# A change to a kernel

A Trainium2 kernel in raw Bass. Each change is traced through the code before it is run; then its result is given, and at the end why.

## The inputs

From the reference program:

~~~python
kernel_name = 'mk_gnn_ffn_d4_gnn_r16_832aa2'
~~~

The reference program's inputs, by name, type and shape:

~~~text
x: float32 [3125, 256]
src: int32 [50000]
dst: int32 [50000]
edge_type_16: int32 [50000]
edge_weight1: float32 [50000, 1]
L0_gnn_W1_l: float32 [256, 256]
L0_gnn_b1: float32 [256]
L0_gnn_W1_r: float32 [256, 256]
L0_gnn_W2_l: float32 [256, 256]
L0_gnn_b2: float32 [256]
L0_gnn_W2_r: float32 [256, 256]
L0_ffn_gamma: float32 [256]
L0_ffn_beta: float32 [256]
L0_ffn_Wr: float32 [256, 8]
L0_ffn_br: float32 [8]
L0_ffn_W1: float32 [8, 256, 512]
L0_ffn_b1: float32 [8, 512]
L0_ffn_W2: float32 [8, 512, 256]
L0_ffn_b2: float32 [8, 256]
L1_gnn_weight: float32 [8, 256, 256]
L1_gnn_w_comp: float32 [16, 8]
L1_gnn_h_bias: float32 [256]
L1_gnn_loop_weight: float32 [256, 256]
L1_ffn_gate_w: float32 [256, 8]
L1_ffn_gate_b: float32 [8]
L1_ffn_w1: float32 [8, 256, 1024]
L1_ffn_b1: float32 [8, 1024]
L1_ffn_w2: float32 [8, 1024, 256]
L1_ffn_b2: float32 [8, 256]
L2_gnn_W: float32 [256, 256]
L2_gnn_att: float32 [4, 128]
L2_ffn_Wg: float32 [256, 8]
L2_ffn_bg: float32 [8]
L2_ffn_W1: float32 [8, 256, 512]
L2_ffn_b1: float32 [8, 512]
L2_ffn_W2: float32 [8, 512, 256]
L2_ffn_b2: float32 [8, 256]
L3_gnn_W1: float32 [256, 256]
L3_gnn_al1: float32 [4, 64]
L3_gnn_ar1: float32 [4, 64]
L3_gnn_b1: float32 [256]
L3_gnn_W2: float32 [256, 256]
L3_gnn_al2: float32 [4, 64]
L3_gnn_ar2: float32 [4, 64]
L3_gnn_b2: float32 [256]
L3_ffn_sW1: float32 [256, 256]
L3_ffn_sb1: float32 [256]
L3_ffn_sW2: float32 [256, 128]
L3_ffn_sb2: float32 [128]
L3_ffn_sW3: float32 [128, 256]
L3_ffn_sb3: float32 [256]
L3_ffn_eW1: float32 [4, 256, 128]
L3_ffn_eb1: float32 [4, 128]
L3_ffn_eW2: float32 [4, 128, 64]
L3_ffn_eb2: float32 [4, 64]
L3_ffn_eW3: float32 [4, 64, 256]
L3_ffn_eb3: float32 [4, 256]
L3_ffn_gW: float32 [256, 4]
L3_ffn_gb: float32 [4]
~~~

## The kernel

This version passes the check below. Parts that the changes do not touch are left out, as marked.

~~~python
from contextlib import ExitStack
import concourse.bass as bass
from concourse import mybir
F32 = mybir.dt.float32
I32 = mybir.dt.int32
BF16 = mybir.dt.bfloat16
ALU = mybir.AluOpType
ACT = mybir.ActivationFunctionType
AX = mybir.AxisListType.X
P = 128
N = 3125
NT = -(-N // P)
NP = NT * P
TAIL = N - (NT - 1) * P
D = 256
KD = D // P
# ... lines 17 to 22 stand in the diff
NBT = NC // CB
R = 16
NB = 8
HEADS = 4
HC = D // HEADS
TW = D + HEADS
U = 5
NI = NT // U
EPS = 1e-5
FAR = -1.0e30
# ... lines 33 to 39 stand in the diff
        self.nc, self.name, self.landed, self.sems, self.ctx = nc, name, landed, [], ExitStack()
    def sb(self, name, shape, dt=F32):
        return self.ctx.enter_context(self.nc.sbuf_tensor(f"{self.name}_{name}", shape, dt))
    def ps(self, name, shape, dt=F32):
        return self.ctx.enter_context(self.nc.psum_tensor(f"{self.name}_{name}", shape, dt))
    def sem(self, name):
        self.sems.append(self.nc.alloc_semaphore(f"{self.name}_{name}"))
        return self.sems[-1]
    def block(self):
# ... lines 49 to 63 left out
class Own:
    def __init__(self, eng, sem):
        self.eng, self.sem, self.total, self.base, self.n = eng, sem, 0, 0, 0
    def loop(self, i, per):
        self.total += self.n
        self.n, self.base, self.per = 0, self.total + i * per, per
    def end(self, count):
        assert self.n == self.per, (self.n, self.per)
        self.total += count * self.per
        self.base, self.n = self.total, 0
    def count(self, ins):
        ins.then_inc(self.sem, 1)
        self.n += 1
    def wait(self):
        self.eng.wait_ge(self.sem, self.base + self.n)
    def step(self, ins):
        self.count(ins)
        self.wait()
def tile_rows(t):
# ... lines 83 to 90 stand in the diff
        e_typ = st.sb("e_typ", [EP, EC], I32)
# ... lines 92 to 143 stand in the diff
            gp.wait_ge(made, 2)
            gp.affine_select(out=m.ident[:, :], in_=m.ident[:, :], compare_op=ALU.not_equal, fill=1.0, base=0,
                             pattern=[[-1, P]], channel_multiplier=1).then_inc(made, 1)
# ... lines 147 to 225 stand in the diff
            ins.then_inc(windows_wide, 1)
class ProductPlace:
    PARTS = 6
    BY_ACT = 4
    RING = 6
    def __init__(self, nc, m, st):
        self.nc, self.m = nc, m
        self.wide = st.sb("wide", [P, NC])
        self.field = st.sb("field", [EP, BY_PRODUCT, 1 + self.PARTS])
        self.code = st.sb("code", [EP, BY_PRODUCT], I32)
        self.part = st.sb("part", [EP, BY_PRODUCT], BF16)
        self.rest = st.sb("rest", [EP, BY_PRODUCT])
        self.which = st.sb("which", [EP, self.RING, NC], BF16)
        self.lane = st.sb("lane", [EP, self.RING, 1 + self.PARTS, P], BF16)
        self.found = st.sb("found", [P, NC], I32)
# ... lines 241 to 243 left out
        self.bits = st.sb("bits", [P, NC], I32)
        self.apart = st.sb("apart", [P, NC])
        self.apart_in = st.sem("apart_in")
        self.sums = st.ps("sums", [P, 2, 512])
        self.wide_in, self.which_in, self.lane_in, self.parts_in, self.used, self.own = (
            st.sem(n) for n in ("wide_in", "which_in", "lane_in", "parts_in", "used", "own"))
    def count(self, gp):
        gp.iota(self.wide[:, :], pattern=[[1, NC]], base=0, channel_multiplier=0, allow_small_or_imprecise_dtypes=True).then_inc(self.wide_in, 1)
    def spread(self, gp):
        gp.iota(self.apart[:, :].rearrange("p (b k) -> p b k", k=CB), pattern=[[0, NBT], [P, CB]], base=0, channel_multiplier=1,
                allow_small_or_imprecise_dtypes=True).then_inc(self.apart_in, 1)
    def fields(self, v):
        me = self.me = Own(v, self.own)
        record = self.m.rec[:, BY_SCATTER:EC, :]
        field, code, part, rest = self.field, self.code[:, :], self.part[:, :], self.rest[:, :]
        weight = record[:, :, 3].bitcast(F32)
# ... lines 260 to 262 left out
        me.step(v.tensor_scalar(code, code, 8, None, ALU.arith_shift_right))
        me.step(v.tensor_copy(field[:, :, 1], code))
        me.step(v.scalar_tensor_tensor(out=field[:, :, 2], in0=field[:, :, 1], scalar=-256.0, in1=rest, op0=ALU.mult, op1=ALU.add))
# ... lines 266 to 268 left out
        me.step(v.tensor_copy(part, weight))
        me.step(v.tensor_copy(field[:, :, 4], part))
        me.step(v.tensor_tensor(rest, weight, field[:, :, 4], ALU.subtract))
# ... lines 272 to 275 left out
    def vector(self, v, j):
# ... lines 277 to 279 left out
        v.scalar_tensor_tensor(out=self.lane[:, u, 0:own_parts, :], in0=self.m.iota[:, :].unsqueeze(1).broadcast_to([P, own_parts, P]),
                               scalar=self.m.toward[:, 0, j:j + 1], in1=self.field[:, j, 0:own_parts].unsqueeze(2).broadcast_to([P, own_parts, P]),
                               op0=ALU.is_equal, op1=ALU.mult).then_inc(self.lane_in, 1)
        v.tensor_scalar(self.which[:, u, :], self.wide[:, :], self.m.toward[:, 1, j:j + 1], None, ALU.is_equal).then_inc(self.which_in, 1)
    def scalar(self, a, j):
        u = j % self.RING
        a.wait_ge(self.lane_in, j + 1)
        for f in range(1 + self.PARTS - self.BY_ACT, 1 + self.PARTS):
            self.nc.scalar.activation(self.lane[:, u, f, :], self.lane[:, u, 0, :], ACT.Copy, scale=self.field[:, j, f:f + 1]).then_inc(self.parts_in, 1)
    def tensor(self, pe, j):
        u = j % self.RING
        pe.wait_ge(self.which_in, j + 1)
        for f in range(1, 1 + self.PARTS):
            if f > self.PARTS - self.BY_ACT:
                pe.wait_ge(self.parts_in, j * self.BY_ACT + f - (self.PARTS - self.BY_ACT))
# ... lines 295 to 298 left out
        me = self.me
# ... lines 300 to 307 left out
    def merge(self, v, scattered):
        me, slot = self.me, self.m.slot
        v.tensor_tensor(slot[:, :, 3].bitcast(F32), scattered[:, :, 3], self.sums[:, 1, 0:NC], ALU.add)
        me.count(v.tensor_tensor(self.source[:, :], scattered[:, :, 0], self.source[:, :], ALU.add))
        me.count(v.tensor_tensor(self.relation[:, :], scattered[:, :, 1], self.relation[:, :], ALU.add))
        me.step(v.tensor_tensor(self.local[:, :], scattered[:, :, 2], self.local[:, :], ALU.add))
        v.wait_ge(self.apart_in, 1)
        me.count(v.tensor_copy(slot[:, :, 2].bitcast(F32), self.local[:, :]))
        me.step(v.scalar_tensor_tensor(out=self.apart[:, :], in0=self.local[:, :], scalar=0.0, in1=self.apart[:, :], op0=ALU.is_lt, op1=ALU.mult))
        v.tensor_tensor(slot[:, :, 0], self.source[:, :], self.apart[:, :], ALU.add)
        v.tensor_tensor(slot[:, :, 1], self.relation[:, :], self.apart[:, :], ALU.add)
def place_edges(nc, m, name, cleared, table, weight):
    UNIT, RING = 8, 6
    EVERY = BY_PRODUCT // NT
    with Stage(nc, name) as st:
        placed, kept = st.sem("placed"), st.sem("kept")
        sent = [st.sem(f"sent{u}") for u in range(RING)]
        zeros = st.sb("zeros", [NP - N, D])
        scattered = st.sb("scattered", [P, NC, 4])
        zeros_in, clearing = st.sem("zeros_in"), st.sem("clearing")
        normed = Norm(nc, m, st, m.X)
        left = LeftProduct(nc, m, st, weight, table)
        product = ProductPlace(nc, m, st)
        block = st.block()
        @block.scalar
        def _(a):
            normed.scalar(a)
            for j in range(BY_PRODUCT):
                product.scalar(a, j)
                if j % EVERY == 2 and j // EVERY < NT:
                    left.columns(a, j // EVERY)
        @block.tensor
        def _(pe):
            for j in range(BY_PRODUCT):
                product.tensor(pe, j)
                t = j // EVERY
                if t < NT:
                    if j % EVERY == 0:
                        left.turn(pe, t)
                    if j % EVERY == 3:
                        left.product(pe, t)
        @block.sync
        def _(sp):
            left.load(sp)
            sp.wait_ge(zeros_in, 1)
            for k in range(2):
                sp.dma_start(cleared[k * NP + N:(k + 1) * NP, :], zeros[:, :]).then_inc(clearing, 16)
# ... lines 355 to 361 stand in the diff
            for j in range(product.RING):
                product.vector(v, j)
            normed.vector(v)
            v.sem_inc(left.ready, NT)
            v.memset(zeros[:, :], 0.0).then_inc(zeros_in, 1)
            for j in range(product.RING, BY_PRODUCT):
                product.vector(v, j)
                if j % EVERY == 2 and 1 <= j // EVERY <= NT:
                    left.vector(v, j // EVERY - 1)
            product.decode(v)
            v.wait_ge(kept, 16)
            product.merge(v, scattered)
        @block.gpsimd
        def _(gp):
            product.count(gp)
            for k in range(BY_SCATTER):
# ... lines 378 to 380 left out
                gp.indirect_dma_start(out=m.slots, out_offset=bass.IndirectOffsetOnAxis(ap=m.place[:, k:k + 1], axis=0),
                                      in_=m.rec[:, k, :], in_offset=None).then_inc(sent[u], 16)
            product.spread(gp)
            for u in range(RING):
                gp.wait_ge(sent[u], 16 * sum(1 for k in range(BY_SCATTER) if k // UNIT % RING == u))
            gp.sem_inc(placed)
class Norm:
    def __init__(self, nc, m, st, source, table=None, scale_shift=None):
# ... lines 389 to 395 left out
        self.own, self.known, self.rooted, self.done, self.stored, self.loaded = (
            st.sem(n) for n in ("norm_own", "known", "rooted", "done", "table_stored", "loaded"))
    def vector(self, v):
        m, source, mv, inv, gb, scale_shift = self.m, self.source, self.mv, self.inv, self.gb, self.scale_shift
        me = Own(v, self.own)
# ... lines 401 to 407 left out
        v.sem_inc(self.known)
# ... lines 409 to 425 left out
        v.sem_inc(self.done)
    def scalar(self, a):
        a.wait_ge(self.known, 1)
        self.nc.scalar.activation(self.std[:, :], self.mv[:, :, 1], ACT.Sqrt, bias=self.eps[:, 0:1]).then_inc(self.rooted, 1)
    def sync(self, sp):
# ... lines 431 to 433 left out
        if self.table is not None:
            sp.wait_ge(self.done, 1)
            sp.dma_start(self.table.rearrange("(t p) d -> p t d", p=P), self.m.XN[:, :, :]).then_inc(self.stored, 16)
# ... lines 437 to 440 left out
        block = st.block()
        @block.vector
        def _(v):
            parts.vector(v)
        @block.scalar
        def _(a):
            parts.scalar(a)
        @block.sync
        def _(sp):
            parts.sync(sp)
# ... lines 451 to 453 left out
class ChunkSort:
# ... lines 455 to 467 left out
        self.keyed, self.keys_in, self.less_in, self.ranked, self.perm_in, self.sorted, self.kept = (
            st.sem(n) for n in ("sort_keyed", "sort_keys_in", "sort_less_in", "sort_ranked", "sort_perm_in", "sort_sorted", "sort_kept"))
        self.flat_in = st.sem("sort_flat_in")
        self.stored = [st.sem(f"sort_stored{u}") for u in range(2)]
        self.count = NC // (2 * QUAD)
# ... lines 473 to 477 left out
    def prepare(self, v, me):
# ... lines 479 to 486 left out
        v.sem_inc(self.keyed)
    def vector(self, v, c):
        i, step = c // self.STEPS, c % self.STEPS
# ... lines 490 to 504 left out
    def tensor(self, pe, c, hot):
        i, step = c // self.STEPS, c % self.STEPS
# ... lines 507 to 515 left out
        if step == 3:
            pe.wait_ge(self.less_in, i + 1)
            if i:
                pe.wait_ge(self.kept, i)
# ... lines 520 to 528 left out
    def scalar(self, a, c):
        m, nc = self.m, self.nc
        i, step = c // self.STEPS, c % self.STEPS
        if step == 7:
# ... lines 533 to 539 left out
            nc.scalar.copy(self.flat[:, i % 2, :], self.colds[:, :, :].rearrange("p j n -> p (j n)")).then_inc(self.kept, 1)
    def sync(self, sp):
        m = self.m
        for i in range(self.count):
            at = self.chunk(i)
            b, q = at // CB, at % CB
            sp.wait_ge(self.kept, i + 1)
# ... lines 547 to 549 left out
class RootProduct:
    STEPS = 16
    def __init__(self, nc, m, st, weight, bias):
        self.nc, self.m, self.weight, self.bias = nc, m, weight, bias
# ... lines 554 to 558 left out
        self.loaded, self.turned_in, self.cols_in, self.total_in, self.kept = (
            st.sem(n) for n in ("root_loaded", "root_turned_in", "root_cols_in", "root_total_in", "root_kept"))
    def load(self, dma):
        dma.dma_start(self.w[:, :, :], self.weight.rearrange("(k p) n -> p k n", p=P)).then_inc(self.loaded, 16)
        dma.dma_start(self.b[:, :], row(self.bias)).then_inc(self.loaded, 16)
    def tensor(self, pe, c):
        t, step = c // self.STEPS, c % self.STEPS
# ... lines 566 to 583 left out
        t, step = c // self.STEPS, c % self.STEPS
# ... lines 585 to 596 left out
        self.nc, self.m, self.weight, self.table = nc, m, weight, table
# ... lines 598 to 601 left out
        self.loaded, self.ready, self.turned_in, self.cols_in, self.total_in, self.made, self.stored = (
            st.sem(n) for n in ("left_loaded", "left_ready", "left_turned_in", "left_cols_in", "left_total_in", "left_made", "left_stored"))
# ... lines 604 to 641 left out
def over_edges(nc, m, name, table, column, weighted=False, parity=None, counting=False, root=None):
    width = D if weighted else TW
    RING, HALF = 2 * CB, CB
    BANKS = 3
    AHEAD = HALF
    with Stage(nc, name, landed=True) as st:
        got = st.sb("got", [P, RING, TW])
        hot = st.sb("hot", [P, RING, P])
# ... lines 650 to 653 left out
        own, hot_in, summed, added, ones_in = (st.sem(n) for n in ("own", "hot_in", "summed", "added", "ones_in"))
        sort = ChunkSort(nc, m, st, parity) if parity is not None else None
        product = RootProduct(nc, m, st, root[0], root[1])
        block = st.block()
        @block.scalar
        def _(a):
            for c in range(NC):
                if sort:
                    sort.scalar(a, c)
                product.scalar(a, c)
        @block.sync
        def _(sp):
            product.load(sp)
            if sort:
                sort.sync(sp)
        @block.gpsimd
        def _(gp):
            gp.wait_ge(ones_in, 1)
            with gp.Fori(0, NC // RING) as i:
                for h in range(2):
                    gp.wait_ge(index_in, i * 2 + h + 1)
                    gp.sem_inc(turn)
                    for r in range(h * HALF, (h + 1) * HALF):
                        gp.indirect_dma_start(out=got[:, r, 0:D], out_offset=None, in_=table,
                                              in_offset=bass.IndirectOffsetOnAxis(ap=index[:, r:r + 1], axis=0)
                                              ).then_inc(rows_in[r], 16)
        @block.vector
        def _(v):
            me = Own(v, own)
            registers = [v.alloc_register(f"{name}_window{j}") for j in range(AHEAD)]
            def make_hot(c):
                if sort and c >= RING and sort.done_with(c - RING):
                    v.wait_ge(sort.sorted, sort.done_with(c - RING))
                place = m.slot[:, c, 2:3].bitcast(F32)
# ... lines 688 to 702 left out
            for c in range(NC):
                if c % AHEAD == 0:
                    v.load(registers, m.window[0:1, c:c + AHEAD])
                    windows = [v.snap(r, min_val=0, max_val=NT - 1) for r in registers]
# ... lines 707 to 720 left out
        def _(pe):
            for c in range(NC):
                pe.wait_ge(hot_in, c + 1)
                pe.wait_ge(rows_in[c % RING], (c // RING + 1) * 16)
                if c >= BANKS:
                    pe.wait_ge(added, c - BANKS + 1)
                nc.tensor.matmul(agg[:, c % BANKS, 0:width], hot[:, c % RING, :], got[:, c % RING, 0:width], start=True, stop=True).then_inc(summed, 1)
                if sort:
                    sort.tensor(pe, c, lambda k: hot[:, k % RING, :])
                product.tensor(pe, c)
def edge_masks(nc, m, name):
    ROWS = CB * HEADS
    with Stage(nc, name) as st:
        spread = st.ps("spread", [ROWS, 2, 4, P])
# ... lines 735 to 739 left out
        copies, own, spread_in, rows_in, differ_in, back_in, ends_in = (
            st.sem(n) for n in ("copies", "own", "spread_in", "rows_in", "differ_in", "back_in", "ends_in"))
        block = st.block()
# ... lines 743 to 803 left out
def sage_between(nc, m, name, weight, table):
    with Stage(nc, name) as st:
        inverse, summed = st.sb("inverse", [P, NT]), st.sb("summed", [P, 2, D])
        own, summed_in = st.sem("own"), st.sem("summed_in")
        left = LeftProduct(nc, m, st, weight, table)
        block = st.block()
        @block.sync
        def _(sp):
            left.load(sp)
            left.store(sp)
        @block.tensor
        def _(pe):
            left.tensor(pe)
        @block.scalar
        def _(a):
            for t in range(NT + 1):
                if t < NT:
                    a.wait_ge(summed_in, t + 1)
                    nc.scalar.activation(m.XN[:, t, :], summed[:, t % 2, :], ACT.Relu).then_inc(left.ready, 1)
                if t:
                    left.columns(a, t - 1)
# ... lines 825 to 839 left out
def sage_end(nc, m, name):
    with Stage(nc, name) as st:
        inverse, summed = st.sb("inverse", [P, NT]), st.sb("summed", [P, NT, D])
        own, summed_in, done = st.sem("own"), st.sem("summed_in"), st.sem("done")
        block = st.block()
# ... lines 845 to 856 left out
def relations_end(nc, m, name):
    with Stage(nc, name) as st:
        summed = st.sb("summed", [P, NT, D])
        summed_in, done = st.sem("summed_in"), st.sem("done")
        block = st.block()
        @block.vector
        def _(v):
            for t in range(NT + 1):
                if t < NT:
                    v.tensor_tensor(summed[:, t, :], m.AGG[:, t, 0:D], m.XN[:, t, :], ALU.add).then_inc(summed_in, 1)
                if t:
                    v.wait_ge(summed_in, t)
                    v.scalar_tensor_tensor(out=m.X[:, t - 1, :], in0=summed[:, t - 1, :], scalar=0.0, in1=m.X[:, t - 1, :],
                                           op0=ALU.max, op1=ALU.add).then_inc(done, 1)
            v.wait_ge(done, NT)
class NormRows:
    def __init__(self, nc, m, st, source, scale_shift=None):
# ... lines 874 to 892 left out
    def root(self, a, g):
        part = slice(g * U, (g + 1) * U)
        a.wait_ge(self.known, g + 1)
        self.nc.scalar.activation(self.std[:, part], self.mv[:, part, 1], ACT.Sqrt, bias=self.eps[:, 0:1],
                                  scale=1.0 + EPS if self.scale_shift else 1.0).then_inc(self.rooted, 1)
    def rows(self, v, me, g):
        part = slice(g * U, (g + 1) * U)
# ... lines 900 to 910 left out
    def scale(self, a, t):
# ... lines 912 to 918 left out
    def __init__(self, nc, m, st, w, width, bias=None, XT=None):
        self.nc, self.m, self.w, self.width, self.bias, self.XT = nc, m, w, width, bias, XT
# ... lines 921 to 952 left out
    def __init__(self, nc, m, st, weight, bias, width, XT=None):
        self.nc, self.m, self.weight, self.bias, self.width, self.XT = nc, m, weight, bias, width, XT
# ... lines 955 to 961 left out
        self.loaded, self.turned_in, self.cols_in, self.wide_in, self.lines_in, self.back_in = (
            st.sem(n) for n in ("loaded", "turned_in", "cols_in", "wide_in", "lines_in", "back_in"))
# ... lines 964 to 1012 left out
def normed_logits(nc, m, name, weight, bias, width, scale_shift=None, XT=None, table=None):
    with Stage(nc, name) as st:
        normed = NormRows(nc, m, st, m.X, scale_shift)
        logits = TurnedLogits(nc, m, st, weight, bias, width, XT)
        own, stored = st.sem("own"), st.sem("stored")
        block = st.block()
        @block.sync
        def _(sp):
            normed.load(sp)
            logits.load(sp)
            if table is not None:
                for g in range(NI):
                    sp.wait_ge(normed.ready, (g + 1) * U)
                    sp.dma_start(table[g * U * P:(g + 1) * U * P, :].rearrange("(t p) d -> p t d", p=P), m.XN[:, g * U:(g + 1) * U, :]).then_inc(stored, 16)
                sp.wait_ge(stored, 16 * NI)
        @block.vector
        def _(v):
            me = Own(v, own)
            normed.start(v, me)
            for g in range(NI + 1):
                if g < NI:
                    normed.statistics(v, me, g)
                if g:
                    normed.rows(v, me, g - 1)
            logits.keep(v)
# ... lines 1038 to 1056 left out
            def _(gp):
                normed.shift(gp)
# ... lines 1059 to 1080 left out
def gates(nc, m, name, experts, kind, weights, biases):
    with Stage(nc, name) as st:
        shape = [P, NT, experts]
        iota = st.sb("iota", [P, experts])
# ... lines 1085 to 1087 left out
        own, counted, asked, raised = (st.sem(n) for n in ("own", "counted", "asked", "raised"))
        columns = BiasColumns(nc, m, st, biases)
        block = st.block()
        asks = [0]
        @block.sync
        def _(sp):
            columns.load(sp)
            weights.begin(sp)
        @block.tensor
        def _(pe):
            columns.turn(pe)
        @block.gpsimd
        def _(gp):
            gp.iota(iota[:, :], pattern=[[1, experts]], base=0, channel_multiplier=0,
                    allow_small_or_imprecise_dtypes=True).then_inc(counted, 1)
        @block.vector
        def _(v):
            me = Own(v, own)
            def spread(ap):
# ... lines 1107 to 1158 left out
        self.loaded, self.turned_in = st.sem("bias_loaded"), st.sem("bias_turned_in")
    def load(self, sp):
        for kept, (rows, _) in zip(self.rows, self.groups):
# ... lines 1162 to 1165 left out
        for kept, (rows, _) in zip(self.rows, self.groups):
# ... lines 1167 to 1176 left out
class Mixing:
# ... lines 1178 to 1180 left out
        self.base = m.XN[:, 0:NB * KD, :].rearrange("p (b k) d -> p b k d", k=KD)
        self.mix = st.sb("mix", [P, R * NB])
        self.sum = st.sb("mix_sum", [P, KD, D])
        self.own, self.loaded = st.sem("mix_own"), st.sem("mix_loaded")
# ... lines 1185 to 1190 left out
    def part(self, v, me, r, half):
# ... lines 1192 to 1198 left out
def relations(nc, m, name, table, made, factors):
    PAIRS = R // 2
    BANKS, RING = 4, 3
    K = len(factors)
    with Stage(nc, name) as st:
# ... lines 1204 to 1210 left out
        own, used, turned_in, cols_in, total_in, by_act, by_dve = (
            st.sem(n) for n in ("own", "used", "turned_in", "cols_in", "total_in", "by_act", "by_dve"))
        got_in, stored = [st.sem(f"got_in{u}") for u in range(2)], [st.sem(f"stored{r}") for r in range(RING)]
        block = st.block()
# ... lines 1215 to 1318 left out
        self.EX, _, self.H = w1.shape
        self.w2 = m.buffer(held, name + "_w2", [P, self.EX, self.H // P, D])
        self.b2 = m.buffer(held, name + "_b2", [P, self.EX, D])
        self.loaded = nc.alloc_semaphore(name + "_loaded")
# ... lines 1323 to 1334 left out
        self.EX, _, self.H = w1.shape
# ... lines 1336 to 1338 left out
        self.loaded = [nc.alloc_semaphore(f"{name}_loaded{u}") for u in range(2)]
# ... lines 1340 to 1351 left out
class SlotSource:
    def __init__(self, nc, m, st, choices, columns, scaled=False):
# ... lines 1354 to 1356 left out
        self.seat_i, self.lane_i = st.sb("seat_i", [P, choices, NT], I32), st.sb("lane_i", [P, choices, NT], I32)
# ... lines 1358 to 1361 left out
        self.filled = st.sb("filled", [P, choices, NT, self.kinds, columns])
        self.value = st.sb("value", [P, choices, NT])
        self.nobody = st.sb("nobody", [P, columns])
        self.late, self.first = st.sb("late", [P, columns]), st.sb("first", [P, columns])
# ... lines 1366 to 1370 left out
    def count(self, gp):
        for out, pattern, base in ((self.value[:, :, :].rearrange("p k t -> p (k t)"), [[P, self.choices * NT]], 1),
                                   (self.nobody[:, :], [[P, self.columns]], 2 * NP + 1)):
            gp.iota(out, pattern=pattern, base=base, channel_multiplier=1, allow_small_or_imprecise_dtypes=True).then_inc(self.numbers, 1)
    def vector(self, v, me):
# ... lines 1376 to 1382 left out
        for n in range(self.choices * NI):
            k, part = n // NI, slice(n % NI * U, (n % NI + 1) * U)
# ... lines 1385 to 1410 left out
        me.step(v.scalar_tensor_tensor(out=self.first[:, :], in0=row_of, scalar=0.0, in1=self.nobody[:, :], op0=ALU.is_equal, op1=ALU.mult))
        me.step(v.tensor_tensor(self.late[:, :], row_of, self.late[:, :], ALU.add))
        me.count(v.scalar_tensor_tensor(out=m.TO[:, :], in0=row_of, scalar=-1.0, in1=self.first[:, :], op0=ALU.add, op1=ALU.add))
# ... lines 1414 to 1421 left out
        hot, ahead, excl = (st.sb(n, shape) for n in ("hot", "ahead", "excl"))
        zeros = st.sb("zeros", [P, NT])
        iota_e, node = st.sb("iota_e", [P, EX]), st.sb("node", [P, NT])
        pos, expert, kept, lost, rowf, spare = (st.sb(n, [P, NT]) for n in ("pos", "expert", "kept", "lost", "rowf", "spare"))
        sums = st.ps("sums", [P, 2, 512])
        own, counted, asked, summed = (st.sem(n) for n in ("own", "counted", "asked", "summed"))
        slots = SlotSource(nc, m, st, 1, EX * room // P, scaled=True)
        block = st.block()
        @block.gpsimd
        def _(gp):
            gp.iota(iota_e[:, :], pattern=[[1, EX]], base=0, channel_multiplier=0,
                    allow_small_or_imprecise_dtypes=True).then_inc(counted, 1)
            gp.iota(node[:, :], pattern=[[P, NT]], base=0, channel_multiplier=1,
                    allow_small_or_imprecise_dtypes=True).then_inc(counted, 1)
            slots.count(gp)
        @block.tensor
        def _(pe):
            pe.wait_ge(asked, 1)
            nc.tensor.matmul(sums[:, 0, 0:NT * EX], m.earlier[:, :], hot[:, :, :].rearrange("p t e -> p (t e)"), start=True, stop=True)
            nc.tensor.matmul(sums[:, 1, 0:NT * EX], m.ones[:, :], hot[:, :, :].rearrange("p t e -> p (t e)"), start=True, stop=True).then_inc(summed, 1)
            slots.tensor(pe)
# ... lines 1443 to 1475 left out
    count, H = weights.EX, weights.H
# ... lines 1477 to 1492 left out
        done, turned_in, cols_in, hid_in, act_in, out_in, out_taken, outs_in, own = (
            st.sem(n) for n in ("done", "turned_in", "cols_in", "hid_in", "act_in", "out_in", "out_taken", "outs_in", "own"))
        block = st.block()
        @block.sync
        def _(sp):
            for e in range(B, count):
                sp.wait_ge(done, e - B + 1)
                weights.load(sp, e)
# ... lines 1501 to 1604 left out
        block = st.block()
# ... lines 1606 to 1612 left out
        def _(sp):
            load(sp, 0)
        @block.scalar
        def _(a):
            load(a, 1)
        @block.vector
        def _(v):
            for n, (k, g) in enumerate(order):
                v.wait_ge(got_in[n], 16)
                if k:
                    v.wait_ge(used, (g * K + k) * U)
                for t in range(g * U, (g + 1) * U):
                    v.scalar_tensor_tensor(out=m.X[:, t, :], in0=got[:, k, t, :], scalar=factors[k][:, t:t + 1], in1=m.X[:, t, :],
                                           op0=ALU.mult, op1=ALU.add).then_inc(used, 1)
class Spread:
    def __init__(self, st, vectors, kind="spread"):
        self.vectors = vectors
        self.tile = st.sb(kind, [P, len(vectors), D])
        self.loaded = st.sem(kind + "_in")
# ... lines 1632 to 1641 left out
def attention_terms(nc, m, name, source, weight, transposed, to_source, to_destination, table, also=None):
# ... lines 1643 to 1649 left out
        spread = Spread(st, [to_source, to_destination])
        product = TileProduct(nc, m, st, w, FULL)
        own, raw_in, turned_over, weights_in, made, stored, also_out, given, also_made = (
            st.sem(n) for n in ("own", "raw_in", "turned_over", "weights_in", "made", "stored", "also_out", "given", "also_made"))
# ... lines 1654 to 1657 left out
        block = st.block()
# ... lines 1659 to 1675 left out
            def _(gp):
                shift.wait(gp)
                for t in range(NT):
                    gp.tensor_tensor(shifted[:, t, :], also[0][:, t, :], shift.tile[:, 0, :], ALU.add).then_inc(also_made, 1)
# ... lines 1680 to 1740 left out
def attention_over_edges(nc, m, name, table):
    HW = HC + 1
    RQ, BANKS = 4, 4
    RING = 3 * CB
    ROWS = CB * HEADS
    PARTS = 3
# ... lines 1747 to 1801 left out
        def _(sp):
            for b in range(NBT):
                if b >= 2:
                    sp.wait_ge(found_in, b - 1)
                sp.dma_start(cold[:, b % 2, :, :].rearrange("p k n -> p (k n)"), m.cold[b * P:(b + 1) * P, :]).then_inc(cold_in[b % 2], 16)
# ... lines 1807 to 2083 left out
        def _(sp):
            if residual is not None:
                for g in range(NI):
                    sp.dma_start(residual[:, g * U:(g + 1) * U, :],
                                 aside[g * U * P:(g + 1) * U * P, :].rearrange("(t p) d -> p t d", p=P)).then_inc(residual_in[g], 16)
            if spread:
                spread.load(sp)
# ... lines 2091 to 2145 left out
            def _(gp):
                for g in range(NI):
                    gp.wait_ge(joined, g + 1)
                    for t in range((g + 1) * U - BY_POOL, (g + 1) * U):
                        gp.tensor_tensor(out[:, t, :], out[:, t, :], value[:, t, :], ALU.add)
# ... lines 2151 to 2223 left out
        def _(sp):
            for i in range(NI):
                sp.wait_ge(out_taken, (i + 1) * J * U)
                if i + 1 < NI:
                    sp.dma_start(out_rows[i * U * P:(i + 1) * U * P, :].rearrange("(t p) d -> p t d", p=P), m.X[:, i * U:(i + 1) * U, :]).then_inc(stored, 16)
                else:
                    sp.dma_start(out_rows[i * U * P:(NT - 1) * P, :].rearrange("(t p) d -> p t d", p=P), m.X[:, i * U:NT - 1, :]).then_inc(stored, 16)
                    sp.dma_start(out_rows[(NT - 1) * P:N, :], m.X[0:TAIL, NT - 1, :]).then_inc(stored, 16)
            sp.wait_ge(stored, 16 * (NI + 1))
        @block.gpsimd
        def _(gp):
            weights.wait(gp)
            for t in range(NT):
                gp.tensor_tensor(m.X[:, t, :], m.X[:, t, :], weights.b3[:, :], ALU.add).then_inc(biased, 1)
# ... lines 2238 to 2323 left out
def place_pairs(nc, m, name, chunks, room):
    EX = 8
    NEVER = 1.0e6
    DEEP = -(-NP // room)
# ... lines 2328 to 2342 left out
        def _(gp):
            for out, step, count, per_partition in ((node, P, NT, 1), (starts, room, DEEP, 0), (number, 1, chunks, 0)):
                gp.iota(out[:, :], pattern=[[step, count]], base=0, channel_multiplier=per_partition,
                        allow_small_or_imprecise_dtypes=True).then_inc(counted, 1)
            slots.count(gp)
        @block.tensor
        def _(pe):
            pe.wait_ge(asked, 1)
            nc.tensor.matmul(sums[:, 0, 0:NT * EX], m.earlier[:, :], hot[:, :, :].rearrange("p t e -> p (t e)"), start=True, stop=True)
            nc.tensor.matmul(sums[:, 1, 0:NT * EX], m.ones[:, :], hot[:, :, :].rearrange("p t e -> p (t e)"), start=True, stop=True).then_inc(summed, 1)
            slots.tensor(pe)
# ... lines 2354 to 2426 left out
        def _(sp):
            for c in range(chunks):
                e = sp.value_load(m.EXPERT[0:1, c:c + 1], min_val=0, max_val=EX - 1)
                if c >= WB:
                    sp.wait_ge(hid_in, c - WB + 1)
                sp.dma_start(w1s[:, c % WB, :, :], weights.w1[bass.ds(e, 1)].rearrange("a (k p) h -> p (a k) h", p=P)).then_inc(w1_in[c % WB], 16)
                if mixing and c == WB - 1:
                    mixing.load(sp)
# ... lines 2435 to 2541 left out
        def sb(name, shape, dt=F32):
            return ctx.enter_context(nc.sbuf_tensor(name, shape, dt))
# ... lines 2544 to 2694 left out
~~~

## The check

Each version is built for the chip and then run in the instruction-level simulator with its race detector on. The run must end, and the outputs must be finite and agree with the reference within bounds. A version can fail by a data race, a semaphore race, a deadlock, NaN or inf, wrong values, a read of memory that it has not written, or a refusal by the build. The simulator fills memory that was never written with NaN and refuses most reads of bytes that still belong to an earlier tile.

## Change 1, to the kernel above

~~~diff
--- before.py
+++ after.py
@@ -17,6 +17,7 @@
 E = 50000
 EP, EC = P, -(-E // P)
 LASTC = E - (EP - 1) * EC
+ROW = 512
 PADS = EP * EC - E
 CB = 16
 NC = -(-((E - NT) // P + NT) // (2 * CB)) * 2 * CB
@@ -33,7 +34,7 @@
 FLT_MAX = 3.4028234663852886e38
 BY_PRODUCT = 192
 BY_SCATTER = EC - BY_PRODUCT
-assert PADS < LASTC and NT % U == 0 and CB * P <= N
+assert PADS < LASTC and NC <= ROW and NT % U == 0 and CB * P <= N
 class Stage:
     left = []
     def __init__(self, nc, name, landed=False):
@@ -83,8 +84,11 @@
     return bass.ds(t * P, P)
 def row(ap):
     return ap.rearrange("(a n) -> a n", a=1)
+BY_VECTOR = 9
+PART = 4
+assert (NT - BY_VECTOR) % PART == 0
 def setup(nc, m, x, src, dst, etype, weight):
-    m.slots = nc.dram_tensor("slots", (NC * P + P, 4), I32).ap()
+    m.slots = nc.dram_tensor("slots", (P * ROW + P, 4), I32).ap()
     with Stage(nc, "sort") as st:
         e_src = st.sb("e_src", [EP, EC], I32)
         e_dst = st.sb("e_dst", [EP, EC], I32)
@@ -92,52 +96,62 @@
         e_wgt = st.sb("e_wgt", [EP, EC])
         win_i = st.sb("win_i", [EP, EC], I32)
         loc_i = st.sb("loc_i", [EP, EC], I32)
+        lane_i = st.sb("lane_i", [EP, EC], I32)
         srcf = st.sb("srcf", [EP, EC])
         typf = st.sb("typf", [EP, EC])
         winf = st.sb("winf", [EP, EC])
-        locf = st.sb("locf", [EP, EC])
-        relr = st.sb("relr", [EP, EC])
         rec, place = m.rec, m.place
-        spare = st.sb("spare", [EP, EC])
+        spare = st.sb("spare", [EP, EC], I32)
         hot = st.sb("hot", [EP, EC, NT])
         rank = st.sb("rank", [EP, EC, NT])
         zeros = st.sb("zeros", [EP, EC])
-        count = st.sb("count", [P, NT])
-        iota_w = st.sb("iota_w", [P, NT])
+        iota_w, minus_w = st.sb("iota_w", [P, NT]), st.sb("minus_w", [P, NT])
+        spread = m.XN[:, :, :].rearrange("p t d -> p (t d)")
+        off = spread[0:EP, 0:2 * EC * PART].rearrange("p (u c w) -> p u c w", u=2, w=PART)
         iota_c = st.sb("iota_c", [P, 4])
         below = st.sb("below", [P, 4, NT])
         win_c = st.sb("win_c", [P, 4])
         wide_win = st.ps("wide_win", [P, 512])
-        windows_made, windows_wide = st.sem("windows_made"), st.sem("windows_wide")
+        windows_made, windows_wide, windows_kept = st.sem("windows_made"), st.sem("windows_wide"), st.sem("windows_kept")
         filled = st.sb("filled", [P, NT])
         filled_i = st.sb("filled_i", [P, NT], I32)
         groups = st.sb("groups", [P, NT])
         upto = st.sb("upto", [P, NT])
         base = st.sb("base", [P, NT])
         placef = st.sb("placef", [EP, EC])
-        empty = st.sb("empty", [P, NC, 4], I32)
+        empty = spread[:, 2 * EC * PART:2 * EC * PART + NC * 4].bitcast(I32).rearrange("p (c w) -> p c w", w=4)
         sums = st.ps("sums", [P, 2, 512])
-        x_zero, x_in, edges_in, blank = st.sem("x_zero"), st.sem("x_in"), st.sem("edges_in"), st.sem("blank")
-        made, iotas, own = st.sem("made"), st.sem("iotas"), st.sem("own")
+        x_zero, x_in, blank = st.sem("x_zero"), st.sem("x_in"), st.sem("blank")
+        dst_in, src_in, typ_in, wgt_in = (st.sem(n) for n in ("dst_in", "src_in", "typ_in", "wgt_in"))
+        made, iotas, spare_made, own, act_own = (st.sem(n) for n in ("made", "iotas", "spare_made", "own", "act_own"))
+        windows_known, hot_in, zeros_in, cast_in, local_in = (st.sem(n) for n in ("windows_known", "hot_in", "zeros_in", "cast_in", "local_in"))
+        minus_in, off_in = st.sem("minus_in"), st.sem("off_in")
         counted, summed, empty_made, empty_out = st.sem("counted"), st.sem("summed"), st.sem("empty_made"), st.sem("empty_out")
         block = st.block()
+        PARTS = (NT - BY_VECTOR) // PART
+        def windows(part):
+            return slice(BY_VECTOR + part * PART, BY_VECTOR + (part + 1) * PART)
         @block.sync
         def _(sp):
-            sp.wait_ge(blank, 4)
             most, full = EP - 16, (EP - 1) * EC
-            for tile, array in ((e_dst, dst), (e_src, src), (e_typ, etype), (e_wgt, weight.rearrange("e a -> (e a)"))):
-                sp.dma_start(tile[0:most, :], array[0:most * EC].rearrange("(p c) -> p c", c=EC)).then_inc(edges_in, 16)
-                sp.dma_start(tile[most:EP - 1, :], array[most * EC:full].rearrange("(p c) -> p c", c=EC)).then_inc(edges_in, 16)
-                sp.dma_start(tile[EP - 1:EP, 0:LASTC], array[full:E].rearrange("(p c) -> p c", c=LASTC)).then_inc(edges_in, 16)
+            for n, (tile, array, loaded) in enumerate(((e_dst, dst, dst_in), (e_src, src, src_in), (e_typ, etype, typ_in),
+                                                       (e_wgt, weight.rearrange("e a -> (e a)"), wgt_in))):
+                sp.wait_ge(blank, n + 1)
+                sp.dma_start(tile[0:most, :], array[0:most * EC].rearrange("(p c) -> p c", c=EC)).then_inc(loaded, 16)
+                sp.dma_start(tile[most:EP - 1, :], array[most * EC:full].rearrange("(p c) -> p c", c=EC)).then_inc(loaded, 16)
+                sp.dma_start(tile[EP - 1:EP, 0:LASTC], array[full:E].rearrange("(p c) -> p c", c=LASTC)).then_inc(loaded, 16)
             sp.wait_ge(x_zero, 1)
             sp.dma_start(m.X[:, 0:NT - 1, :], x[0:(NT - 1) * P, :].rearrange("(t p) d -> p t d", p=P)).then_inc(x_in, 16)
             sp.dma_start(m.X[0:TAIL, NT - 1, :], x[(NT - 1) * P:N, :]).then_inc(x_in, 16)
             sp.wait_ge(empty_made, 2)
-            sp.dma_start(m.slots[0:NC * P, :].rearrange("(p c) w -> p (c w)", p=P), empty[:, :, :].rearrange("p c w -> p (c w)")).then_inc(empty_out, 16)
+            sp.dma_start(m.slots[0:P * ROW, :].rearrange("(p c) w -> p c w", p=P)[:, 0:NC, :], empty[:, :, :]).then_inc(empty_out, 16)
             sp.wait_ge(x_in, 32)
             sp.wait_ge(empty_out, 16)
         @block.gpsimd
         def _(gp):
+            gp.iota(iota_w[:, :], pattern=[[1, NT]], base=0, channel_multiplier=0, allow_small_or_imprecise_dtypes=True).then_inc(iotas, 1)
+            gp.iota(minus_w[:, :], pattern=[[-1, NT]], base=0, channel_multiplier=0, allow_small_or_imprecise_dtypes=True).then_inc(minus_in, 1)
+            gp.memset(zeros[:, :], 0.0).then_inc(zeros_in, 1)
             gp.memset(m.X[:, NT - 1, :], 0.0).then_inc(x_zero, 1)
             gp.memset(m.ident[:, :], 0.0).then_inc(made, 1)
             gp.memset(m.earlier[:, :], 1.0).then_inc(made, 1)
@@ -147,79 +161,99 @@
             gp.affine_select(out=m.earlier[:, :], in_=m.earlier[:, :], compare_op=ALU.is_gt, fill=0.0, base=0,
                              pattern=[[1, P]], channel_multiplier=-1).then_inc(made, 1)
             gp.memset(m.ones[:, :], 1.0).then_inc(made, 1)
-            for out, pattern, mult in ((m.iota[:, :], [[1, P]], 0), (iota_w[:, :], [[1, NT]], 0),
-                                       (iota_c[:, :], [[P, 4]], 1), (m.number[:, :], [[1, 1]], 1)):
+            for out, pattern, mult in ((iota_c[:, :], [[P, 4]], 1), (m.iota[:, :], [[1, P]], 0), (m.number[:, :], [[1, 1]], 1)):
                 gp.iota(out, pattern=pattern, base=0, channel_multiplier=mult,
                         allow_small_or_imprecise_dtypes=True).then_inc(iotas, 1)
-            gp.iota(spare[:, :], pattern=[[1, EC]], base=NC * P - E, channel_multiplier=EC,
-                    allow_small_or_imprecise_dtypes=True).then_inc(iotas, 1)
+            gp.iota(spare[:, :], pattern=[[1, EC]], base=P * ROW - E, channel_multiplier=EC).then_inc(spare_made, 1)
+            gp.memset(empty[:, :, :], 0).then_inc(empty_made, 1)
+            gp.wait_ge(empty_made, 1)
+            gp.memset(empty[:, :, 2:3].bitcast(F32), -1.0).then_inc(empty_made, 1)
+        @block.scalar
+        def _(a):
+            a.wait_ge(minus_in, 1)
+            a.wait_ge(windows_known, 1)
+            for part in range(PARTS):
+                if part >= 2:
+                    a.wait_ge(hot_in, part - 1)
+                for j in range(PART):
+                    w = BY_VECTOR + part * PART + j
+                    ins = nc.scalar.activation(off[:, part % 2, :, j], winf[:, :], ACT.Abs, bias=minus_w[0:EP, w:w + 1])
+                ins.then_inc(off_in, 1)
+                a.wait_ge(off_in, part + 1)
+                nc.scalar.activation(hot[:, :, windows(part)], off[:, part % 2, :, :], ACT.Relu, scale=-1.0, bias=1.0).then_inc(hot_in, 1)
+            a.wait_ge(src_in, 48)
+            nc.scalar.copy(srcf[:, :], e_src[:, :]).then_inc(cast_in, 1)
+            nc.scalar.copy(rec[:, :, 0].bitcast(F32), e_src[:, :])
+            a.wait_ge(typ_in, 48)
+            nc.scalar.copy(typf[:, :], e_typ[:, :]).then_inc(cast_in, 1)
+            a.wait_ge(local_in, 1)
+            nc.scalar.copy(rec[:, :, 2].bitcast(F32), loc_i[:, :])
+            a.wait_ge(wgt_in, 48)
+            nc.scalar.copy(rec[:, :, 3].bitcast(F32), e_wgt[:, :])
+            a.wait_ge(windows_wide, 1)
+            nc.scalar.copy(m.winb[:, :], wide_win[:, 0:NC]).then_inc(act_own, 1)
+            a.wait_ge(act_own, 1)
+            nc.scalar.copy(m.window[:, :], m.winb[0:1, :]).then_inc(windows_kept, 1)
         @block.vector
         def _(v):
             me = Own(v, own)
-            v.memset(e_dst[:, :], NT * P).then_inc(blank, 1)
-            v.memset(e_src[:, :], 0).then_inc(blank, 1)
-            v.memset(e_typ[:, :], 0).then_inc(blank, 1)
-            v.memset(e_wgt[:, :], 0.0).then_inc(blank, 1)
-            me.step(v.memset(empty[:, :, :], 0))
-            v.memset(empty[:, :, 2:3].bitcast(F32), -1.0).then_inc(empty_made, 1)
-            v.memset(zeros[:, :], 0.0).then_inc(empty_made, 1)
-            me.step(v.memset(count[:, :], 0.0))
-            v.wait_ge(edges_in, 192)
-            v.wait_ge(empty_made, 2)
+            late = slice(EP - 32, EP)
+            v.memset(e_dst[late, LASTC:EC], NT * P).then_inc(blank, 1)
+            v.memset(e_src[late, LASTC:EC], 0).then_inc(blank, 1)
+            v.memset(e_typ[late, LASTC:EC], 0).then_inc(blank, 1)
+            v.memset(e_wgt[late, LASTC:EC], 0.0).then_inc(blank, 1)
+            me.step(v.memset(filled[:, :], 0.0))
+            v.wait_ge(dst_in, 48)
             me.step(v.tensor_scalar(win_i[:, :], e_dst[:, :], 7, None, ALU.arith_shift_right))
-            me.step(v.tensor_scalar(loc_i[:, :], e_dst[:, :], P - 1, None, ALU.bitwise_and))
             me.step(v.tensor_copy(winf[:, :], win_i[:, :]))
-            me.step(v.tensor_copy(locf[:, :], loc_i[:, :]))
-            me.step(v.tensor_copy(srcf[:, :], e_src[:, :]))
-            me.step(v.tensor_copy(typf[:, :], e_typ[:, :]))
-            me.step(v.scalar_tensor_tensor(out=relr[:, :], in0=srcf[:, :], scalar=float(R), in1=typf[:, :], op0=ALU.mult, op1=ALU.add))
-            me.step(v.tensor_copy(rec[:, :, 0].bitcast(F32), srcf[:, :]))
-            me.step(v.tensor_copy(rec[:, :, 1].bitcast(F32), relr[:, :]))
-            me.step(v.tensor_copy(rec[:, :, 2].bitcast(F32), locf[:, :]))
-            me.step(v.tensor_copy(rec[:, :, 3].bitcast(F32), e_wgt[:, :]))
-            v.wait_ge(iotas, 5)
-            me.step(v.tensor_tensor(hot[:, :, :], winf[:, :].unsqueeze(2).broadcast_to([EP, EC, NT]),
-                                    iota_w[0:EP, :].unsqueeze(1).broadcast_to([EP, EC, NT]), ALU.is_equal))
-            v.tensor_reduce(count[0:EP, :], hot[:, :, :].rearrange("p c w -> p w c"), AX, ALU.add).then_inc(counted, 1)
+            v.sem_inc(windows_known)
+            v.wait_ge(iotas, 1)
+            me.step(v.tensor_tensor(hot[:, :, 0:BY_VECTOR], winf[:, :].unsqueeze(2).broadcast_to([EP, EC, BY_VECTOR]),
+                                    iota_w[0:EP, 0:BY_VECTOR].unsqueeze(1).broadcast_to([EP, EC, BY_VECTOR]), ALU.is_equal))
+            v.wait_ge(zeros_in, 1)
+            v.tensor_scalar(loc_i[:, :], e_dst[:, :], P - 1, None, ALU.bitwise_and).then_inc(local_in, 1)
+            for w in range(NT):
+                if w >= BY_VECTOR and (w - BY_VECTOR) % PART == 0:
+                    v.wait_ge(hot_in, (w - BY_VECTOR) // PART + 1)
+                ins = v.tensor_tensor_scan(rank[:, :, w], hot[:, :, w], zeros[:, :], 0.0, ALU.add, ALU.add)
+            ins.then_inc(counted, 1)
+            v.wait_ge(cast_in, 2)
+            v.scalar_tensor_tensor(out=rec[:, :, 1].bitcast(F32), in0=srcf[:, :], scalar=float(R), in1=typf[:, :], op0=ALU.mult, op1=ALU.add)
+            v.wait_ge(counted, 1)
             v.wait_ge(summed, 1)
-            me.step(v.tensor_scalar(filled[:, :], sums[:, 1, 0:NT], float(P - 1), None, ALU.add))
-            me.step(v.tensor_copy(filled_i[:, :], filled[:, :]))
+            me.step(v.tensor_scalar(base[:, :], sums[:, 1, 0:NT], float(P - 1), None, ALU.add))
+            me.step(v.tensor_copy(filled_i[:, :], base[:, :]))
             me.step(v.tensor_scalar(filled_i[:, :], filled_i[:, :], 7, None, ALU.arith_shift_right))
             me.step(v.tensor_copy(groups[:, :], filled_i[:, :]))
-            me.step(v.memset(filled[:, :], 0.0))
             me.step(v.tensor_tensor_scan(upto[:, :], groups[:, :], filled[:, :], 0.0, ALU.add, ALU.add))
             me.step(v.tensor_tensor(groups[:, :], upto[:, :], groups[:, :], ALU.subtract))
             me.step(v.scalar_tensor_tensor(out=base[:, :], in0=groups[:, :], scalar=float(P), in1=sums[:, 0, 0:NT], op0=ALU.mult, op1=ALU.add))
             me.step(v.tensor_scalar(base[:, :], base[:, :], -1.0, None, ALU.add))
             for w in range(NT):
-                ins = v.tensor_tensor_scan(rank[:, :, w], hot[:, :, w], zeros[:, :], base[0:EP, w:w + 1], ALU.add, ALU.add)
-            me.step(ins)
-            me.step(v.tensor_tensor(rank[:, :, :], rank[:, :, :], hot[:, :, :], ALU.mult))
-            me.step(v.tensor_reduce(placef[:, :], rank[:, :, :], AX, ALU.add))
-            me.step(v.tensor_copy(place[:, :], placef[:, :]))
-            me.step(v.tensor_scalar(win_i[:, :], place[:, :], 7, None, ALU.arith_shift_right))
-            me.step(v.tensor_scalar(loc_i[:, :], place[:, :], P - 1, None, ALU.bitwise_and))
-            me.step(v.tensor_copy(winf[:, :], win_i[:, :]))
-            me.step(v.tensor_copy(locf[:, :], loc_i[:, :]))
-            me.step(v.scalar_tensor_tensor(out=placef[:, :], in0=locf[:, :], scalar=float(NC), in1=winf[:, :], op0=ALU.mult, op1=ALU.add))
-            me.step(v.tensor_copy(m.toward[:, 0, :], locf[:, BY_SCATTER:EC]))
-            me.step(v.scalar_tensor_tensor(out=spare[:, :], in0=spare[:, :], scalar=float(NC * P), in1=spare[:, :], op0=ALU.is_ge, op1=ALU.mult))
-            me.step(v.tensor_tensor(placef[:, :], placef[:, :], spare[:, :], ALU.add))
-            me.step(v.tensor_tensor(m.toward[:, 1, :], winf[:, BY_SCATTER:EC], spare[:, BY_SCATTER:EC], ALU.add))
-            me.step(v.tensor_copy(place[:, :], placef[:, :]))
+                ins = v.scalar_tensor_tensor(out=rank[:, :, w], in0=rank[:, :, w], scalar=base[0:EP, w:w + 1], in1=hot[:, :, w], op0=ALU.add, op1=ALU.mult)
+            me.count(ins)
+            v.wait_ge(iotas, 4)
             me.step(v.tensor_tensor(below[:, :, :], upto[:, :].unsqueeze(1).broadcast_to([P, 4, NT]),
                                     iota_c[:, :].unsqueeze(2).broadcast_to([P, 4, NT]), ALU.is_le))
             me.step(v.tensor_reduce(win_c[:, :], below[:, :, :], AX, ALU.add))
             v.tensor_scalar(win_c[:, :], win_c[:, :], float(NT - 1), None, ALU.min).then_inc(windows_made, 1)
-            v.wait_ge(windows_wide, 1)
-            me.step(v.tensor_copy(m.winb[:, :], wide_win[:, 0:NC]))
-            me.step(v.tensor_copy(m.window[:, :], m.winb[0:1, :]))
+            me.step(v.tensor_reduce(placef[:, :], rank[:, :, :], AX, ALU.add))
+            me.step(v.tensor_copy(place[:, :], placef[:, :]))
+            me.count(v.tensor_scalar(win_i[:, :], place[:, :], 7, None, ALU.arith_shift_right))
+            me.step(v.tensor_scalar(lane_i[:, :], place[:, :], P - 1, None, ALU.bitwise_and))
+            v.wait_ge(spare_made, 1)
+            me.count(v.tensor_copy(m.toward[:, 0, :], lane_i[:, BY_SCATTER:EC]))
+            me.count(v.scalar_tensor_tensor(out=spare[:, :], in0=spare[:, :], scalar=float(P * ROW), in1=spare[:, :], op0=ALU.is_ge, op1=ALU.mult))
+            me.step(v.scalar_tensor_tensor(out=place[:, :], in0=lane_i[:, :], scalar=float(ROW), in1=win_i[:, :], op0=ALU.mult, op1=ALU.add))
+            me.count(v.tensor_tensor(m.toward[:, 1, :], win_i[:, BY_SCATTER:EC], spare[:, BY_SCATTER:EC], ALU.add))
+            me.step(v.tensor_tensor(place[:, :], place[:, :], spare[:, :], ALU.add))
+            v.wait_ge(windows_kept, 1)
         @block.tensor
         def _(pe):
             pe.wait_ge(made, 5)
             pe.wait_ge(counted, 1)
-            nc.tensor.matmul(sums[:, 0, 0:NT], m.earlier[:, :], count[:, :], start=True, stop=True)
-            nc.tensor.matmul(sums[:, 1, 0:NT], m.ones[:, :], count[:, :], start=True, stop=True).then_inc(summed, 1)
+            nc.tensor.matmul(sums[:, 0, 0:NT], m.earlier[:, :], rank[:, EC - 1, :], start=True, stop=True)
+            nc.tensor.matmul(sums[:, 1, 0:NT], m.ones[:, :], rank[:, EC - 1, :], start=True, stop=True).then_inc(summed, 1)
             pe.wait_ge(windows_made, 1)
             for j in range(4):
                 ins = nc.tensor.transpose(wide_win[:, j * P:(j + 1) * P], win_c[:, j:j + 1].broadcast_to([P, P]), m.ident[:, :])
@@ -355,7 +389,7 @@
             sp.wait_ge(clearing, 32)
             left.store(sp)
             sp.wait_ge(placed, 1)
-            sp.dma_start(scattered[:, :, :], m.slots[0:NC * P, :].rearrange("(p c) w -> p c w", p=P).bitcast(F32)).then_inc(kept, 16)
+            sp.dma_start(scattered[:, :, :], m.slots[0:P * ROW, :].rearrange("(p c) w -> p c w", p=P)[:, 0:NC, :].bitcast(F32)).then_inc(kept, 16)
         @block.vector
         def _(v):
             product.fields(v)
~~~

### Trace

1. The hunks in order:
 - Constants: `ROW = 512`, an assert `NC <= ROW`, `BY_VECTOR = 9`, `PART = 4`.
 - `m.slots` grows to P*ROW+P rows.
 - Setup buffers: `lane_i`, `minus_w` and `off` are new, `spare` becomes I32, `locf`, `relr` and `count` go, `off` and `empty` are views of `m.XN`. `edges_in` is split in four, and about ten semaphores are new.
 - sync: one load semaphore per array; the blank layout has pitch ROW.
 - gpsimd: takes `iota_w`, `minus_w`, `zeros`, `empty` and the I32 `spare`.
 - scalar: a new stream (16 windows of `hot`, casts, `rec` columns 0, 2, 3, `winb`, `window`).
 - vector: narrow blanks, scans from 0.0 before the matmul, base added later, integer place.
 - tensor: reads `rank[:, EC - 1, :]`.
 - place_edges: reads back with pitch ROW.

2. Constants. N=3125 gives NT=25. EC=391, LASTC=50000-127*391=343, PADS=48. (49975//128)+25=415, which rounds up to NC=416, and 416 <= 512. (25-9)%4=0, so PARTS=4. BY_SCATTER=199. Both asserts hold.

3. Blanks and loads. `late` is partitions 96..127, columns 343..390. Only row 127 lacks data there; rows 96..126 are overwritten by the loads. Can a load land before its blank? `sp.wait_ge(blank, n + 1)` precedes each array's three loads, and the blanks come from Vector in the order dst, src, typ, wgt, a strict FIFO. Start partition 96 with 32 partitions is one quadrant. Each array has its own semaphore, and 3*16=48 is awaited in full, so no partial count is used. Row 127's other columns come from the third DMA. Every byte is written.

4. The `m.XN` views. `off` takes floats 0..3127 (2*391*4) and `empty` takes 3128..4791 (416*4). XN has 25*256=6400 per partition, so they fit and are disjoint. Could `rec`, `place` or `toward` share XN? In place_edges those are read while the norm produces XN, so they must be separate. XN's own allocation line is left out. The last reader of `empty` is awaited by `sp.wait_ge(empty_out, 16)`, and the last reader of `off` precedes the scalar increment of `windows_kept`. Nothing leaks into the next stage.

5. GpSimd. `empty` is cleared, `empty_made` 1 is awaited, column 2 gets -1.0, and 2 is reached; sync waits for 2. `iotas` reaches 1 with `iota_w`, then 2, 3, 4 with `iota_c`, `m.iota`, `number`. Vector waits 1 before using `iota_w` and 4 before `iota_c`. `minus_w` has `minus_in`, `zeros` has `zeros_in`, `spare` has `spare_made`. `made` still reaches 5. All targets are SBUF, so legal for GpSimd.

6. Scalar hot loop. winf is finished when `v.sem_inc(windows_known)` runs, because the step before waits on its completion; a sequencer increment is therefore safe.
 - Part 0: w=9..12 write `off[:, 0, :, j]`, the fourth brings `off_in` to 1, awaited before Relu reads. The Trainium skill gives ScalarE a strict FIFO, so the earlier three are covered.
 - Part 1: half 1, windows 13..16, `off_in` 2.
 - Part 2: waits `hot_in` 1, the Relu of part 0, before rewriting half 0.
 - Part 3: waits `hot_in` 2, windows 21..24, ends with `hot_in` 4.
 The value is Relu(1-|win-w|), exactly 1 at equality and 0 at integers elsewhere; a pad's window 25 gives 0 for all w<=24. Are Abs and Relu legal? The Trainium skill's ScalarE page lists both as cheap functions found in every set, with scale and bias as immediates or per-partition operands. A bias of 1.0 depends on how the builder supplies the constant, which is not printed; it is a small risk.

7. `hot` between engines. Vector writes windows 0..8; scalar writes 9..24. The bytes interleave but are disjoint. Scan w=9 waits `hot_in` 1, w=13 waits 2, w=17 waits 3, w=21 waits 4. Windows 0..8 were stepped, and zeros awaited.

8. Scans and matmul. The last scan raises `counted`; with Vector's in-order queue all 25 are finished. `rank[:, 390, :]` is each partition's own inclusive total per window, on all 128 partitions, which equals the old `count`. PE waits `counted` 1 and `made` 5. Does Vector rewrite `rank` while PE reads? `v.wait_ge(summed, 1)` stands before, and matmuls complete in order. The two outputs lie in separate banks.

9. Base. sums+127 goes to `base`, is converted, shifted, and scanned against `filled`, zeroed earlier by a step. `base` is then rewritten after its reader's step. The new `(rank + base) * hot` equals the old `(base + cumulative) * hot`. Values stay below 53248, exact in fp32. Each in-place update reads and writes the same elements. The `counted` wait covers the scan outputs before these reads. `me.count(ins)` is covered by the step on `below`, before `placef` reduces `rank`.

10. Place. win_i=place>>7 is at most 415 and lane_i=place&127. The step after `lane_i` also covers the counted `win_i`. `place` becomes lane*512+win, at most 127*512+415=65439. For edge i, spare is 15536+i; i=49999 gives 65535, below 65536, so zero. Pads i=50000..50047 give 65536..65583, inside 65664 rows. In `toward[:, 1]` a pad gets at least 65536 and matches no chunk. The `spare` count is awaited by the `place` step before both later readers. Is the old `loc_i` overwritten while scalar copies it? No, `lane_i` is a separate tile, which closes that hazard.

11. Records. Vector's column 1 waits `cast_in` 2, raised only after both casts. Column 2 waits `local_in`; column 3 waits `wgt_in` 48. Their unsignalled writes precede scalar's later `windows_kept`, which Vector awaits; scalar's FIFO covers them. Int32 values below 2^24 convert exactly.

12. Cycle check. Vector needs `hot_in` 4 and `cast_in` 2; scalar needs `windows_known`, then `local_in`, both raised before the scans, and the loads. Scalar reaches `windows_wide` after these; PE raises it after `windows_made`, which Vector raises before waiting on `windows_kept`. No cycle. The PSUM read by scalar of `wide_win` follows the transposes' increment, and `winb` is awaited through `act_own` before `window` reads it.

13. Read back. Place lane*512+c matches `rearrange("(p c) w -> p c w", p=P)` on 65536 rows, c=512, cut to 416. The blank writes precisely these columns; columns 416..511 are neither written nor read. Pads sit at columns 343 and up, beyond the 199 scattered, so the extra rows are not used. Merge works on the 416 columns as before.

14. No fault is found. SBUF use falls, since `empty` alone frees 6656 bytes per partition. The riskiest new access is Vector's scan over `hot` windows made by scalar, closed by `v.wait_ge(hot_in, (w - BY_VECTOR) // PART + 1)`. What remains is builder support for the constant bias and the hidden owner of XN. The forecast is a pass.

Verdict before the run: it passes the check (chance of passing: 84 in 100).

### Result

The version passed the check. It also gave the right result on a Trainium2 chip.

## Why change 1 passed

A near version failed with a data race:

~~~text
RaceCondition: Single-core race (core 0)
WRITE(sort_loc_i) without proper synchronization with prior op READ(sort_loc_i) which is Activation instruction #24, but this WRITE is only synchronized with Activation instructions through #23.
Prior Instruction I-132 : ACT TensorCopy wait:S[sort_local_in]>=1 out=[dt.float32@rec_2_set+2:[[1564, 128], [4, 391]]] in=[dt.int32@sort_loc_i_set:[[391, 128], [1, 391]]] 
[cut]
~~~

From that version to this one:

~~~diff
--- before.py
+++ after.py
@@ -97,4 +97,5 @@
         win_i = st.sb("win_i", [EP, EC], I32)
         loc_i = st.sb("loc_i", [EP, EC], I32)
+        lane_i = st.sb("lane_i", [EP, EC], I32)
         srcf = st.sb("srcf", [EP, EC])
         typf = st.sb("typf", [EP, EC])
@@ -106,5 +107,6 @@
         zeros = st.sb("zeros", [EP, EC])
         iota_w, minus_w = st.sb("iota_w", [P, NT]), st.sb("minus_w", [P, NT])
-        off = st.sb("off", [EP, 2, EC, PART])
+        spread = m.XN[:, :, :].rearrange("p t d -> p (t d)")
+        off = spread[0:EP, 0:2 * EC * PART].rearrange("p (u c w) -> p u c w", u=2, w=PART)
         iota_c = st.sb("iota_c", [P, 4])
         below = st.sb("below", [P, 4, NT])
@@ -118,5 +120,5 @@
         base = st.sb("base", [P, NT])
         placef = st.sb("placef", [EP, EC])
-        empty = st.sb("empty", [P, NC, 4], I32)
+        empty = spread[:, 2 * EC * PART:2 * EC * PART + NC * 4].bitcast(I32).rearrange("p (c w) -> p c w", w=4)
         sums = st.ps("sums", [P, 2, 512])
         x_zero, x_in, blank = st.sem("x_zero"), st.sem("x_in"), st.sem("blank")
@@ -239,9 +241,9 @@
             me.step(v.tensor_copy(place[:, :], placef[:, :]))
             me.count(v.tensor_scalar(win_i[:, :], place[:, :], 7, None, ALU.arith_shift_right))
-            me.step(v.tensor_scalar(loc_i[:, :], place[:, :], P - 1, None, ALU.bitwise_and))
+            me.step(v.tensor_scalar(lane_i[:, :], place[:, :], P - 1, None, ALU.bitwise_and))
             v.wait_ge(spare_made, 1)
-            me.count(v.tensor_copy(m.toward[:, 0, :], loc_i[:, BY_SCATTER:EC]))
+            me.count(v.tensor_copy(m.toward[:, 0, :], lane_i[:, BY_SCATTER:EC]))
             me.count(v.scalar_tensor_tensor(out=spare[:, :], in0=spare[:, :], scalar=float(P * ROW), in1=spare[:, :], op0=ALU.is_ge, op1=ALU.mult))
-            me.step(v.scalar_tensor_tensor(out=place[:, :], in0=loc_i[:, :], scalar=float(ROW), in1=win_i[:, :], op0=ALU.mult, op1=ALU.add))
+            me.step(v.scalar_tensor_tensor(out=place[:, :], in0=lane_i[:, :], scalar=float(ROW), in1=win_i[:, :], op0=ALU.mult, op1=ALU.add))
             me.count(v.tensor_tensor(m.toward[:, 1, :], win_i[:, BY_SCATTER:EC], spare[:, BY_SCATTER:EC], ALU.add))
             me.step(v.tensor_tensor(place[:, :], place[:, :], spare[:, :], ALU.add))
~~~

The easiest place to break is the local index read across engines. Vector writes `loc_i` and raises `local_in`. Scalar then runs `nc.scalar.copy(rec[:, :, 2].bitcast(F32), loc_i[:, :])`, which has no increment of its own.

In the near version Vector later wrote `loc_i` again with `P - 1, None, ALU.bitwise_and` on `place`. Its last wait on Scalar before that was `v.wait_ge(cast_in, 2)`.

The printed Scalar stream gives four parts of five activations, 20. The `srcf` copy is 21, the `rec` column 0 copy 22, the `typf` copy 23 with the second `cast_in`, and the `loc_i` copy 24. That matches the message: the write is synchronized only "through #23", while the read is "#24". The message names the reader; the writer is likely that second `bitwise_and`.

The rule comes from the message: a write must be ordered after an earlier read on another engine. Here the second result goes to `lane_i`, and its three uses (the write, `m.toward[:, 0, :]`, the `place` product) all name `lane_i`. `loc_i` is written once, so no write follows the read. `v.wait_ge(windows_kept, 1)` comes only at Vector's end, after a later Scalar instruction, and could not have protected the earlier rewrite.

The trace in hindsight. The forecast was right. Step 10 decided it: "No, `lane_i` is a separate tile" closes exactly the near version's race, although step 14 ranked the `hot` scans as the riskiest access. Recounted: NC 416, views 3128 and 1664 elements, highest place 65439, pads 65536 to 65583, 6656 bytes for `empty`. Step 4 rested on the left-out allocation of XN, and step 6 left the constant bias 1.0 to the builder. The pass settles that the build accepts that bias and that no conflict over XN shows in the simulator; the chip run gave the right result.

To carry over. When work moves to another engine, list every later write to each tile that engine reads, and check that the writer's last wait on that engine covers the read, or that the write goes to a tile of its own.
